# A change to a kernel

A Trainium2 kernel in raw Bass. Each change is traced through the code before it is run; then its result is given, and at the end why.

## The inputs

From the reference program:

~~~python
kernel_name = 'mk_perceiver_d2_seqx_r4_2e2080'
~~~

The reference program's inputs, by name, type and shape:

~~~text
x: float32 [1, 256, 512]
ctx_2048: float32 [1, 4096, 512]
L0_xattn_Wq: float32 [512, 512]
L0_xattn_Wk: float32 [512, 512]
L0_xattn_Wv: float32 [512, 512]
L0_attn_Wq: float32 [512, 512]
L0_attn_bq: float32 [512]
L0_attn_Bq: float32 [16, 512]
L0_attn_Aq: float32 [512, 16]
L0_attn_Wk: float32 [512, 512]
L0_attn_bk: float32 [512]
L0_attn_Bk: float32 [16, 512]
L0_attn_Ak: float32 [512, 16]
L0_attn_Wv: float32 [512, 512]
L0_attn_bv: float32 [512]
L0_attn_Bv: float32 [16, 512]
L0_attn_Av: float32 [512, 16]
L0_attn_Wo: float32 [512, 512]
L0_attn_bo: float32 [512]
L0_attn_Bo: float32 [16, 512]
L0_attn_Ao: float32 [512, 16]
L0_ffn_gate_w: float32 [16, 512]
L0_ffn_w_gate: float32 [16, 512, 352]
L0_ffn_w_up: float32 [16, 512, 352]
L0_ffn_w_down: float32 [16, 352, 512]
L0_ffn_ws_gate: float32 [512, 704]
L0_ffn_ws_up: float32 [512, 704]
L0_ffn_ws_down: float32 [704, 512]
L1_xattn_wq: float32 [512, 512]
L1_xattn_bq: float32 [512]
L1_xattn_wkv: float32 [1024, 512]
L1_xattn_bkv: float32 [1024]
L1_xattn_wp: float32 [512, 512]
L1_xattn_bp: float32 [512]
L1_attn_wq: float32 [512, 512]
L1_attn_wk: float32 [512, 128]
L1_attn_wv: float32 [512, 128]
L1_attn_wo: float32 [512, 512]
L1_ffn_wg: float32 [32, 512]
L1_ffn_w1: float32 [32, 512, 192]
L1_ffn_v1: float32 [32, 512, 192]
L1_ffn_w2: float32 [32, 192, 512]
~~~

## The kernel

This version passes the check below. Parts that the changes do not touch are left out, as marked.

~~~python
from contextlib import ExitStack
import concourse.bass as bass
import numpy as np
from concourse import mybir
F32 = mybir.dt.float32
F32R = mybir.dt.float32r
F16 = mybir.dt.float16
BF16 = mybir.dt.bfloat16
I32 = mybir.dt.int32
ALU = mybir.AluOpType
ACT = mybir.ActivationFunctionType
AX = mybir.AxisListType.X
P = 128
D = 512
NC = D // P
L = 256
NT = L // P
M = 4096
MT = M // P
# ... lines 20 to 23 left out
def stage_setup(nc, ctx, A):
# ... lines 25 to 27 left out
    g.xnT = ctx.enter_context(nc.sbuf_tensor("x_norm_T", [P, NC, L], F32))
    g.ident = ctx.enter_context(nc.sbuf_tensor("ident", [P, P], F32))
    g.ident16 = ctx.enter_context(nc.sbuf_tensor("ident16", [P, P], F16))
    g.ones = ctx.enter_context(nc.sbuf_tensor("ones", [P, P], F32))
    g.zeros = ctx.enter_context(nc.sbuf_tensor("zeros", [P, 512], BF16))
    g.neg_half = ctx.enter_context(nc.sbuf_tensor("neg_half", [P, 64], F32))
    g.psum = ctx.enter_context(nc.psum_tensor("psum", [P, 8, 512], F32))
    g.bank = [g.psum[:, i, :] for i in range(8)]
    g.norms = 0
    g.step, g.var_ready, g.rstd_ready, g.normed, g.turned = (
        ctx.enter_context(nc.semaphore("norm_" + n)) for n in ("step", "var_ready", "rstd_ready", "normed", "turned"))
    loaded = ctx.enter_context(nc.semaphore("x_loaded"))
    cleared = ctx.enter_context(nc.semaphore("ident_cleared"))
    made = ctx.enter_context(nc.semaphore("ident_made"))
    with nc.semaphore("first_of_stages") as first:
# ... lines 43 to 45 left out
        def _(sp):
            sp.dma_start(g.x[:, :, :], A["x"]).then_inc(loaded, 16)
            sp.wait_ge(loaded, 16)
# ... lines 49 to 70 left out
            def _(sp):
                if i:
                    sp.sem_clear(g.stage_semaphores)
                prefetch(sp)
# ... lines 75 to 90 left out
            def _(pool):
                pool.wait_ge(g.var_ready, i + 1)
                pool.tensor_tensor(rstd[:, :], veps[:, :], g.neg_half[:, 0:NT], ALU.pow).then_inc(g.rstd_ready, 1)
# ... lines 94 to 103 left out
            def _(act):
                act.wait_ge(g.turned, 2 * i + 2)
                act.activation(g.xnT[:, 2:4, :].rearrange("p c n -> p (c n)"), g.bank[1][:, :], ACT.Copy)
# ... lines 107 to 110 left out
        def _(sp):
            sp.dma_start(out, g.x[:, :, :]).then_inc(stored, 16)
            sp.wait_ge(stored, 16)
# ... lines 114 to 118 left out
class WeightSplit:
    def __init__(self, nc, ctx, tag, src, raw, hi, lo):
        self.src, self.raw, self.hi, self.lo = src, raw, hi, lo
        self.loaded = [ctx.enter_context(nc.semaphore(f"{tag}loaded{c}")) for c in range(NC)]
# ... lines 123 to 132 left out
def product3(pe, out, a, b, start, stop):
    pe.matmul(out, a[0], b[0], start=start, stop=False, skip_group_check=True)
    pe.matmul(out, a[1], b[0], start=False, stop=False, skip_group_check=True)
    return pe.matmul(out, a[0], b[1], start=False, stop=stop, skip_group_check=True)
RSQRT_STEPS = 10
# ... lines 138 to 149 left out
def stage_cross0(nc, g, A):
    with ExitStack() as ctx:
        def sb(name, shape, dt):
            return ctx.enter_context(nc.sbuf_tensor("x0_" + name, shape, dt))
        def sem(name):
            return ctx.enter_context(nc.semaphore("x0_" + name))
# ... lines 156 to 158 left out
        SLOTS = 4
        K_STEPS = RSQRT_STEPS + 2
# ... lines 161 to 171 left out
        def prefetch(sp):
# ... lines 173 to 217 left out
        def turns(eng, body, rounds=MT // SLOTS - 1):
            for half in range(2):
                at = half * MT
# ... lines 221 to 228 left out
        with nc.Block() as block:
# ... lines 230 to 240 left out
            def _(pool):
                pool.memset(vals[:, :, :, XHD:XHD + 1], 1.0).then_inc(consts_ready, 1)
            @block.tensor
            def _(pe):
# ... lines 245 to 275 left out
                def weigh(n, s, grp):
                    pe.wait_ge(probs_ready, 4 * n + grp + 1 + 2)
                    for q in range(4):
                        at = (q % 2) * 2 * L + (q // 2) * L
# ... lines 280 to 312 left out
                def body(n, s, at):
                    half = half_of(at)
# ... lines 315 to 397 left out
            def _(dve):
# ... lines 399 to 409 left out
                def norm_two(n):
                    count = n * (K_STEPS // 2)
# ... lines 412 to 418 left out
                def stack(n, s):
# ... lines 420 to 448 left out
                count = NT + 1 + RSQRT_STEPS
# ... lines 450 to 490 left out
            def _(act):
                for b in range(2):
                    act.activation(oT[:, 4 + 2 * b:6 + 2 * b, :].rearrange("p a n -> p (a n)"), acc[b],
                                   ACT.Copy).then_inc(oT_ready, 1)
# ... lines 495 to 520 left out
def attention_core(nc, g, tag, pairs, scale, q_of, k_of, pv_of, mask, outT):
    LAG, TAKE_LAG, S_BANKS, SLOTS = 4, 2, 4, 5
    items = pairs * NT
    with ExitStack() as ctx:
        def sb(name, shape, dt):
            return ctx.enter_context(nc.sbuf_tensor(tag + name, shape, dt))
        def sem(name):
            return ctx.enter_context(nc.semaphore(tag + name))
# ... lines 529 to 539 left out
        with nc.Block() as block:
            @block.tensor
            def _(pe):
# ... lines 543 to 553 left out
                def values(p):
                    pe.wait_ge(probsT_ready, NT * p + NT)
                    for v, a, kt, o, start in pv_of(p):
                        last = pe.matmul(o, v, probsT[:, p % 2, kt, a, :], start=start, stop=True,
                                         skip_group_check=True)
# ... lines 559 to 571 left out
            def _(dve):
                def scores_of(i):
                    return g.bank[i % S_BANKS][:, :].rearrange("p (a k) -> p a k", a=2)
                def hide(i):
# ... lines 576 to 614 left out
            def _(pool):
                for i in range(items):
                    pool.wait_ge(inverse_ready, i + 1)
                    pool.tensor_scalar(probs[:, i % SLOTS, 0, :], probs[:, i % SLOTS, 0, :],
                                       inverse[:, i, 0:1], None, ALU.mult).then_inc(probs_a_ready, 1)
# ... lines 620 to 645 left out
A_H, A_HD, RANK, LORA = 16, 32, 16, 0.5
def stage_attn0(nc, g, A):
    with ExitStack() as ctx:
        def sb(name, shape, dt):
            return ctx.enter_context(nc.sbuf_tensor("a0_" + name, shape, dt))
        def sem(name):
            return ctx.enter_context(nc.semaphore("a0_" + name))
        names = "qkvo"
        w = [sb("w" + n, [P, NC, D], F32) for n in names]
        down = sb("down", [P, NC, 4, RANK], F32)
        up = sb("up", [RANK + 1, 4, D], F32)
# ... lines 657 to 665 left out
        def prefetch(sp):
            sp.dma_start(down[:, :, :, :], A["a0_down"]).then_inc(down_loaded, 16)
            sp.dma_start(up[:, :, :], A["a0_up"]).then_inc(up_loaded, 16)
            for n in (1, 0, 2, 3):
                sp.dma_start(w[n][:, :, :], A["a0_w" + names[n] + "T"]).then_inc(w_loaded[n], 16)
# ... lines 671 to 673 left out
            def _(pool):
                pool.memset(low[:, :, :], 1.0).then_inc(low_cleared, 1)
                pool.memset(k_pad[:, :, :], 0.0).then_inc(pad_cleared, 1)
# ... lines 677 to 752 left out
            def _(dve):
                dve.wait_ge(low2, 1)
                dve.tensor_scalar(low[0:RANK, 3, :], g.bank[0][0:RANK, 0:L], LORA, None,
                                  ALU.mult).then_inc(low2_made, 1)
                for t in range(NT):
                    dve.wait_ge(out_done, t + 1)
                    dve.tensor_tensor(g.x[:, t, :], g.x[:, t, :], g.bank[2 + t][:, :], ALU.add)
B_H, B_HD, B_KV = 32, 16, 8
def stage_attn1(nc, g, A):
    with ExitStack() as ctx:
        def sb(name, shape, dt):
            return ctx.enter_context(nc.sbuf_tensor("a1_" + name, shape, dt))
        def sem(name):
            return ctx.enter_context(nc.semaphore("a1_" + name))
# ... lines 767 to 779 left out
        def prefetch(sp):
            for dst, name, s in ((wk, "a1_wk", wk_loaded), (wq, "a1_wq", wq_loaded), (wv, "a1_wv", wv_loaded),
                                 (wo, "a1_wo", wo_loaded)):
                sp.dma_start(dst[:, :, :], A[name]).then_inc(s, 16)
            sp.dma_start(rows[:, :], A["rows16"]).then_inc(rows_loaded, 16)
# ... lines 785 to 787 left out
            def _(pool):
                pool.memset(v[:, :, :, :, :].rearrange("p t h s d -> p (t h s d)"), 0.0).then_inc(v_cleared, 1)
                pool.memset(mask[:, :, :].rearrange("p t n -> p (t n)"), 0.0).then_inc(mask_cleared, 1)
                pool.wait_ge(mask_cleared, 1)
                for t in range(NT):
                    pool.affine_select(out=mask[:, t, :], in_=mask[:, t, :], compare_op=ALU.is_ge, fill=-1e10,
                                       base=-P * t, pattern=[[1, L]], channel_multiplier=-1)
# ... lines 795 to 811 left out
            def _(dve):
                dve.wait_ge(rows_loaded, 16)
                dve.wait_ge(k_done, 1)
                for h in range(0, B_H // 2):
                    m, j = h // 8, h % 8
                    dve.tensor_scalar(k_pad[:, h, :], g.bank[6 + m // 2][:, (m % 2) * L:(m % 2 + 1) * L],
                                      rows[:, j:j + 1], None, ALU.mult)
# ... lines 819 to 856 left out
            def _(dve):
                for t in range(NT):
                    dve.wait_ge(out_done, t + 1)
                    dve.tensor_tensor(g.x[:, t, :], g.x[:, t, :], g.bank[2 + t][:, :], ALU.add)
Y_H, Y_HD = 16, 32
Y_PAIRS = Y_H // 2
QMAX = 127.0
def round_to_grid(dve, tiles, grid, per_grid, done, count):
    T = range(len(tiles))
    def col(a, i):
        return a[:, i:i + 1]
    for step, run in enumerate((
            lambda i: dve.tensor_reduce(col(grid, i), tiles[i], AX, ALU.max, apply_absolute_value=True),
            lambda i: dve.tensor_scalar(col(grid, i), col(grid, i), 1.0 / QMAX, 1e-8, ALU.mult, ALU.max),
            lambda i: dve.reciprocal(col(per_grid, i), col(grid, i)),
            lambda i: dve.tensor_scalar(tiles[i], tiles[i], col(per_grid, i), ROUND, ALU.mult, ALU.add),
            lambda i: dve.tensor_scalar(tiles[i], tiles[i], ROUND + QMAX, ROUND - QMAX, ALU.min, ALU.max),
# ... lines 874 to 881 left out
def stage_cross1(nc, g, A):
    with ExitStack() as ctx:
        def sb(name, shape, dt, c=ctx):
            return c.enter_context(nc.sbuf_tensor("x1_" + name, shape, dt))
        def sem(name):
            return ctx.enter_context(nc.semaphore("x1_" + name))
# ... lines 888 to 890 left out
        bias = sb("bias", [P, 2, NC], F32)
# ... lines 892 to 902 left out
        with ExitStack() as c1:
# ... lines 904 to 917 left out
            def prefetch(sp):
# ... lines 919 to 927 left out
                def _(pool):
                    pool.memset(q_hi[:, :, :].bitcast(F32), 0.0).then_inc(pads_cleared, 1)
                    for c in range(NC):
                        kv.rest(pool, c)
# ... lines 932 to 997 left out
        with ExitStack() as c2:
# ... lines 999 to 1009 left out
            def turns(eng, body):
                with eng.Fori(0, CHUNKS // 2 - 1) as i:
                    body(2 * i, 0, True, True)
                    body(2 * i + 1, 1, True, True)
                body(CHUNKS - 2, 0, True, False)
                body(CHUNKS - 1, 1, False, False)
# ... lines 1016 to 1052 left out
                    def body(k, u, prep, more):
                        if prep:
                            for s in range(2):
                                low(2 * k + 2 + s, s, 1 - u)
# ... lines 1057 to 1116 left out
                    def body(k, u, prep, more):
                        if prep:
                            act.wait_ge(scores_ready, 32 * k + 1)
                            for s in range(2):
                                for w in range(UNITS):
                                    take(2 * k + 2 + s, s, 1 - u, w, 16 * (k + 1))
# ... lines 1123 to 1160 left out
        with nc.sbuf_tensor("x1_peak", [P, NT, Y_H], F32) as peak, nc.sbuf_tensor("x1_peakT", [Y_H, L], F32R) as peakT:
            peak_found, peak_turned, peak_taken, peak_placed = (
                sem(n) for n in ("peak_found", "peak_turned", "peak_taken", "peak_placed"))
            with nc.Block() as block:
                @block.vector
                def _(dve):
                    dve.tensor_reduce(peak[:, :, :], peaks[:, :, :, :], AX, ALU.max).then_inc(peak_found, 1)
                    dve.wait_ge(peak_turned, 1)
                    dve.tensor_scalar(peakT[:, :], g.bank[0][0:Y_H, 0:L], -1.0, None, ALU.mult).then_inc(peak_taken, 1)
                @block.tensor
                def _(pe):
                    for b in g.bank[4:8]:
                        pe.matmul(b[:, :], g.zeros[:, 0:P], g.zeros[:, :], start=True, stop=False,
                                  skip_group_check=True)
# ... lines 1175 to 1179 left out
                def _(pool):
                    pool.memset(k_stack[3 * Y_HD:3 * Y_HD + 1, 0, :, :].bitcast(F32), 1.0)
                @block.scalar
                def _(act):
                    act.activation(k_stack[3 * Y_HD:3 * Y_HD + 1, 1, :, :].rearrange("p h (a n) -> p (h a) n", n=P),
                                   g.ones[3 * Y_HD:3 * Y_HD + 1, :].unsqueeze(1).to_broadcast([1, 2 * Y_H, P]),
                                   ACT.Copy)
                @block.sync
                def _(sp):
                    load_keys(sp, 0, 0)
                    sp.wait_ge(peak_taken, 1)
                    sp.dma_start(q_stack[3 * Y_HD:3 * Y_HD + 1, :, :].bitcast(F32), peakT[:, :].bitcast(F32)).then_inc(peak_placed, 16)
                    load_keys(sp, 1, 1)
                    sp.wait_ge(peak_placed, 16)
        with ExitStack() as c4:
# ... lines 1195 to 1202 left out
            def turns(eng, body):
# ... lines 1204 to 1209 left out
            with nc.Block() as block:
                @block.sync
                def _(sp):
                    with sp.Fori(0, MT // 4 - 1) as i:
                        for s in range(2):
                            sp.wait_ge(s_ready, 16 * (2 * i + s) + 16)
                            load_keys(sp, 2 * i + s + 2, s)
# ... lines 1217 to 1222 left out
                    def body(T, v, first, prep):
                        if prep:
                            pool.wait_ge(pv_done, 8 * T + RING)
                            fetch(T + 1, 1 - v % 2)
# ... lines 1227 to 1256 left out
                def _(pe):
                    def add_up(p, src):
                        for a in range(2):
                            h = 2 * p + a
                            grp, q = h // 4, (h % 4 + 2) % 4
                            last = pe.matmul(g.bank[6 + grp // 2][32 * q:32 * q + 32, (grp % 2) * L:(grp % 2 + 1) * L],
                                             g.ones[:, 0:32], src[:, p, a * L:(a + 1) * L], start=False, stop=False,
                                             skip_group_check=True)
# ... lines 1265 to 1275 left out
                    def body(T, v, first, prep):
# ... lines 1277 to 1279 left out
                        for p in range(0, Y_PAIRS, 2):
# ... lines 1281 to 1289 left out
                            if p == LAG:
                                pe.wait_ge(v_ready, T + 1)
# ... lines 1292 to 1298 left out
                    pe.sem_inc(pv_done, RING)
# ... lines 1300 to 1307 left out
        with ExitStack() as c5:
# ... lines 1309 to 1317 left out
            (bv_loaded, bp_loaded, acc_taken, turned, inverted, divided, biased, step, rounded, o_turned, o_taken,
             projected) = (sem("f_" + n) for n in (
                 "bv_loaded", "bp_loaded", "acc_taken", "turned", "inverted", "divided", "biased", "step",
                 "rounded", "o_turned", "o_taken", "projected"))
            with nc.Block() as block:
                @block.sync
                def _(sp):
                    sp.dma_start(bv[:, :], A["x1_bv"]).then_inc(bv_loaded, 16)
                    sp.dma_start(bp[:, :], A["x1_bp"]).then_inc(bp_loaded, 16)
                @block.scalar
                def _(act):
                    for dst, b in ((oT, 4), (sT, 6)):
                        for i in range(2):
                            act.activation(dst[:, 2 * i:2 * i + 2, :].rearrange("p a n -> p (a n)"),
                                           g.bank[b + i][:, :], ACT.Copy).then_inc(acc_taken, 1)
                    for b in range(2):
                        act.wait_ge(o_turned, b + 1)
                        act.activation(oqT[:, 2 * b:2 * b + 2, :].rearrange("p c n -> p (c n)"), g.bank[4 + b][:, :],
                                       ACT.Copy).then_inc(o_taken, 1)
# ... lines 1337 to 1361 left out
                def _(dve):
                    for t in range(NT):
                        dve.wait_ge(turned, t + 1)
                        sums = g.bank[2 + t][:, :].rearrange("p (g j d) -> p g j d", g=4, j=4)
                        dve.reciprocal(inv[:, t, :, :], sums[:, :, :, 0]).then_inc(inverted, 1)
# ... lines 1367 to 1369 left out
                        for j in (0, 2):
                            dve.tensor_tensor(o4[:, :, j:j + 2, :], v4[:, :, j:j + 2, :],
                                              inv[:, t, :, 2 - j:4 - j].unsqueeze(3).to_broadcast([P, 4, 2, Y_HD]),
                                              ALU.mult).then_inc(divided, 1)
                    dve.wait_ge(bv_loaded, 16)
                    for t in range(NT):
                        dve.wait_ge(divided, 2 * t + 2)
                        dve.tensor_tensor(o[:, t, :], o[:, t, :], bv[:, :], ALU.add).then_inc(biased, 1)
                    dve.wait_ge(biased, NT)
                    round_to_grid(dve, [o[:, t, :] for t in range(NT)], grid, per_grid, step, 0)
                    dve.sem_inc(rounded, 1)
# ... lines 1381 to 1383 left out
def stage_moe(nc, g, A, tag, experts, best, hidden, shared, normalise):
    total = experts + shared
    widths = [min(P, hidden - f) for f in range(0, hidden, P)]
    FC = len(widths)
    FULL = sum(w == P for w in widths)
    PACKED = widths[-1] <= P // 2
# ... lines 1390 to 1392 left out
    PAD = 8 - best
    with ExitStack() as ctx:
        def sb(name, shape, dt, c=ctx):
            return c.enter_context(nc.sbuf_tensor(tag + name, shape, dt))
        def sem(name):
            return ctx.enter_context(nc.semaphore(tag + name))
        x_hi = sb("x_hi", [P, NC, L], F32R)
        x_lo = sb("x_lo", [P, NC, L], F32R)
        route = sb("route", [P, NT, total], F32)
        gu_raw = sb("gu_raw", [P, 2, NC, 2 * hidden], F32)
        gu_hi = sb("gu_hi", [P, 2, NC, 2 * hidden], F32R)
        gu_lo = sb("gu_lo", [P, 2, NC, 2 * hidden], F32R)
        dn_raw = sb("dn_raw", [P, 2, FC, D], F32)
        dn_hi = sb("dn_hi", [P, 2, FC, D], F32R)
        dn_lo = sb("dn_lo", [P, 2, FC, D], F32R)
        gate = sb("gate", [P, NC, experts], F32)
        scores = sb("scores", [P, NT, experts + PAD], F32)
        marked = sb("marked", [P, NT, experts + PAD], F32)
        top = sb("top", [P, NT, 8], F32)
        stat = sb("stat", [P, NT, 4], F32)
        gate_loaded, logits_ready, shift_ready, exps_ready, step, x_rounded, x_split = (sem(n) for n in (
            "gate_loaded", "logits_ready", "shift_ready", "exps_ready", "step", "x_rounded", "x_split"))
        logits = [g.bank[6 + t][:, 0:experts] for t in range(NT)]
        silu = sb("silu", [P, FC, L], F32)
        h = sb("h", [P, FC, L], F32)
        h_hi = sb("h_hi", [P, 2, FC, L], F32R)
        h_lo = sb("h_lo", [P, 2, FC, L], F32R)
        gu_loaded = [sem("gu_loaded0"), sem("gu_loaded1")]
        dn_loaded = [sem("dn_loaded0"), sem("dn_loaded1")]
        gu_rounded, w_rounded, gu_split, w_split, gu_done, silu_ready, h_ready, h_rounded, h_split, y_done, y_added = (
            sem(n) for n in ("gu_rounded", "w_rounded", "gu_split", "w_split", "gu_done", "silu_ready", "h_ready",
                             "h_rounded", "h_split", "y_done", "y_added"))
        part_split = sem("part_split")
        LOADS = 2 if FULL < FC else 1
        AHEAD = {2: ((0, 1, 2), (3,)), 3: ((0, 1), (2,), (3,))}[FC]
        gu_bank, y_bank = g.bank[0:FC], g.bank[4:8]
        def load_up(sp, e, u):
            sp.dma_start(gu_raw[:, u, :, :], A[tag + "gu"][e]).then_inc(gu_loaded[u], 16)
        def load_down(sp, e, u):
            d = A[tag + "down"][e]
            sp.dma_start(dn_raw[:, u, 0:FULL, :],
                         d[0:FULL * P].rearrange("(f p) n -> p f n", p=P)).then_inc(dn_loaded[u], 16)
            if FULL < FC:
                sp.dma_start(dn_raw[rows[-1], u, FULL, :], d[FULL * P:hidden]).then_inc(dn_loaded[u], 16)
        def prefetch(sp):
            sp.dma_start(gate[:, :, :], A[tag + "gate"]).then_inc(gate_loaded, 16)
            for e in range(2):
                load_up(sp, e, e)
                load_down(sp, e, e)
        stage_layernorm(nc, g, "ln_" + tag, prefetch)
        def turns(eng, body):
            with eng.Fori(0, total // 2 - 1) as i:
                body(2 * i, 0, True, True)
                body(2 * i + 1, 1, True, True)
            body(total - 2, 0, True, False)
            body(total - 1, 1, False, False)
        with nc.Block() as block:
            @block.sync
            def _(sp):
                with sp.Fori(0, total // 2 - 1) as i:
                    for u in range(2):
                        sp.wait_ge(gu_split, NC * (2 * i + u) + NC)
# ... lines 1455 to 1462 left out
            def _(act):
                def round_up(u, c):
                    act.activation(gu_hi[:, u, c, :], gu_raw[:, u, c, :], ACT.Copy).then_inc(gu_rounded, 1)
                def round_down(u, loaded):
                    act.wait_ge(dn_loaded[u], loaded)
                    for dst, src in zip(down_parts(dn_hi, u), down_parts(dn_raw, u)):
                        last = act.activation(dst, src, ACT.Copy)
                    last.then_inc(w_rounded, 1)
                def activate(e, f):
                    act.wait_ge(gu_done, FC * e + f + 1)
                    act.wait_ge(h_ready, FC * e + f + 1)
                    act.activation(silu[rows[f], f, :], gu_bank[f][0:widths[f], 0:L],
                                   ACT.Silu).then_inc(silu_ready, 1)
                act.activation(x_hi[:, :, :], g.xnT[:, :, :], ACT.Copy).then_inc(x_rounded, 1)
                act.wait_ge(gu_loaded[0], 16)
                for c in range(NC):
                    round_up(0, c)
                act.wait_ge(shift_ready, 1)
                for t in range(NT):
                    act.activation(scores[:, t, 0:experts], logits[t], ACT.Exp,
                                   bias=stat[:, t, 0:1], accum_out=stat[:, t, 1:2]).then_inc(exps_ready, 1)
                round_down(0, 16 * LOADS)
                act.wait_ge(gu_loaded[1], 16)
# ... lines 1486 to 1490 left out
                def body(e, u, prep, more):
                    if more:
                        act.wait_ge(gu_loaded[u], 8 * (e - u) + 32)
                        act.wait_ge(gu_done, FC * e + FC)
# ... lines 1495 to 1500 left out
                    if more:
                        act.wait_ge(y_done, 2 * e + 2)
# ... lines 1503 to 1505 left out
            def _(pool):
                def split_down(e, u):
                    pool.wait_ge(w_rounded, e + 1)
                    parts = list(zip(down_parts(dn_lo, u), down_parts(dn_raw, u), down_parts(dn_hi, u)))
                    for k, (lo, raw, hi) in enumerate(parts):
                        pool.tensor_tensor(lo, raw, hi.bitcast(F32), ALU.subtract).then_inc(part_split, 1)
                        pool.wait_ge(part_split, len(parts) * e + k + 1)
                    pool.sem_inc(w_split, 1)
                def body(e, u, prep, more):
                    if more:
                        split_down(e + 2, u)
# ... lines 1517 to 1520 left out
            def _(dve):
                def after(ins, n):
                    ins.then_inc(step, 1)
                    dve.wait_ge(step, n)
                    return n + 1
                def find_maximum():
# ... lines 1527 to 1531 left out
                    dve.wait_ge(logits_ready, 1)
                    for t in range(NT):
                        n = after(dve.tensor_reduce(top[:, t, 0:1], logits[t], AX, ALU.max), n)
                    dve.tensor_scalar(stat[:, :, 0:1], top[:, :, 0:1], -1.0, None, ALU.mult).then_inc(shift_ready, 1)
                    return n
                def route_tokens(n):
                    dve.wait_ge(exps_ready, NT)
# ... lines 1539 to 1551 left out
                def split_up(e, u, c):
                    dve.wait_ge(gu_rounded, NC * e + c + 1)
                    dve.tensor_tensor(gu_lo[:, u, c, :], gu_raw[:, u, c, :], gu_hi[:, u, c, :].bitcast(F32),
                                      ALU.subtract).then_inc(gu_split, 1)
                def hide(e, u, f):
                    r = rows[f]
                    ups = gu_bank[f][r, 0:L] if PACKED and f == FC - 1 else gu_bank[f][r, L:2 * L]
                    dve.wait_ge(silu_ready, FC * e + f + 1)
                    dve.tensor_tensor(h[r, f, :], silu[r, f, :], ups, ALU.mult).then_inc(h_ready, 1)
                    dve.wait_ge(h_ready, FC * e + f + 1 + FC)
                    dve.tensor_copy(h_hi[r, u, f, :], h[r, f, :]).then_inc(h_rounded, 1)
                    dve.wait_ge(h_rounded, FC * e + f + 1)
                    dve.tensor_tensor(h_lo[r, u, f, :], h[r, f, :], h_hi[r, u, f, :].bitcast(F32),
                                      ALU.subtract).then_inc(h_split, 1)
                def add(e, u, t):
                    dve.wait_ge(y_done, 2 * e + t + 1)
                    dve.scalar_tensor_tensor(out=g.x[:, t, :], in0=y_bank[2 * u + t][:, :],
                                             scalar=route[:, t, bass.ds(e, 1)], in1=g.x[:, t, :], op0=ALU.mult,
                                             op1=ALU.add).then_inc(y_added, 1)
                dve.sem_inc(h_ready, FC)
                dve.sem_inc(y_added, 4)
                dve.wait_ge(x_rounded, 1)
                dve.tensor_tensor(x_lo[:, :, :], g.xnT[:, :, :], x_hi[:, :, :].bitcast(F32),
                                  ALU.subtract).then_inc(x_split, 1)
                for c in range(NC):
                    split_up(0, 0, c)
                n = find_maximum()
                for c in range(NC):
                    split_up(1, 1, c)
                route_tokens(n)
                for f in range(FC):
                    hide(0, 0, f)
                def body(e, u, prep, more):
                    for f in range(FC):
                        if more:
                            for c in AHEAD[f]:
                                split_up(e + 2, u, c)
                        if prep:
                            hide(e + 1, 1 - u, f)
                    for t in range(NT):
                        dve.wait_ge(y_added, 2 * e + t + 3)
                        add(e, u, t)
                turns(dve, body)
            @block.tensor
            def _(pe):
                def up(e, u):
                    for f, w in enumerate(widths):
                        if f == 0:
                            pe.wait_ge(gu_split, NC * e + NC)
                        if not (isinstance(e, int) and e == 0):
                            pe.wait_ge(h_ready, FC * e + f + 1)
                        if PACKED and f == FC - 1:
                            parts = [(0, 2 * w, 2 * f * P)]
                        elif PACKED:
                            parts = [(half, w, (2 * f + half) * P) for half in range(2)]
                        else:
                            parts = [(half, w, half * hidden + f * P) for half in range(2)]
                        for half, wide, at in parts:
                            o = gu_bank[f][0:wide, half * L:(half + 1) * L]
                            for c in range(NC):
                                last = product3(pe, o, [b[:, u, c, at:at + wide] for b in (gu_hi, gu_lo)],
                                                [b[:, c, :] for b in (x_hi, x_lo)], c == 0, c == NC - 1)
                        last.then_inc(gu_done, 1)
                def down(e, u):
                    pe.wait_ge(w_split, e + 1)
                    pe.wait_ge(h_split, FC * e + FC)
                    for t in range(NT):
                        pe.wait_ge(y_added, 2 * e + t + 1)
                        for f in range(FC):
                            last = product3(pe, y_bank[2 * u + t][:, :],
                                            [b[rows[f], u, f, t * P:(t + 1) * P] for b in (h_hi, h_lo)],
                                            [b[rows[f], u, f, :] for b in (dn_hi, dn_lo)], f == 0, f == FC - 1)
                        last.then_inc(y_done, 1)
                pe.wait_ge(gate_loaded, 16)
                for t in range(NT):
                    for c in range(NC):
                        last = pe.matmul(logits[t], g.xnT[:, c, t * P:(t + 1) * P],
                                         gate[:, c, :], start=(c == 0), stop=(c == NC - 1))
                last.then_inc(logits_ready, 1)
                pe.wait_ge(x_split, 1)
                up(0, 0)
                def body(e, u, prep, more):
                    if prep:
                        up(e + 1, 1 - u)
                    down(e, u)
                turns(pe, body)
# ... lines 1638 to 1644 stand in the diff
    with ExitStack() as ctx:
        g = stage_setup(nc, ctx, A)
        for name in stages:
            STAGES[name](nc, g, A)
        stage_finish(nc, ctx, g, out)
def chunked(w):
    return np.ascontiguousarray(w.reshape(-1, P, w.shape[-1]).transpose(1, 0, 2))
def lay_out(inputs):
    a = {k: np.asarray(v) for k, v in inputs.items()}
    ctx_rows = a["ctx_2048"][0]
    out = {
        "x": np.ascontiguousarray(a["x"][0].reshape(NT, P, D).transpose(1, 0, 2)),
        "ctxT": np.ascontiguousarray(ctx_rows.reshape(MT, P, NC, P).transpose(0, 3, 2, 1).reshape(MT, P, D)),
        "x0_wqT": chunked(a["L0_xattn_Wq"].T),
    }
    kv = np.concatenate([a["L0_xattn_Wk"], a["L0_xattn_Wv"]], axis=0)
    wk, wv = kv[0::2], kv[1::2]
    out["x0_wkvT"] = chunked(np.concatenate([w[D // 2 * half:D // 2 * (half + 1)] for half in range(2)
                                             for w in (wk, wv)], axis=0).T)
    out["a0_down"] = np.ascontiguousarray(np.stack([chunked(a[f"L0_attn_B{n}"].T) for n in "qkvo"], axis=2))
    out["a0_up"] = np.ascontiguousarray(np.stack(
        [np.concatenate([a[f"L0_attn_A{n}"].T, a[f"L0_attn_b{n}"][None]], axis=0) for n in "qkvo"], axis=1))
    for n in "qkvo":
        out[f"a0_w{n}T"] = chunked(a[f"L0_attn_W{n}"].T)
    out["a1_wq"] = chunked(a["L1_attn_wq"])
    wk = a["L1_attn_wk"].reshape(D, B_KV, 1, B_HD)
    out["a1_wk"] = chunked(np.broadcast_to(wk, (D, B_KV, B_H // B_KV, B_HD)).reshape(D, D))
    out["a1_wv"] = chunked(a["L1_attn_wv"])
    out["a1_wo"] = chunked(a["L1_attn_wo"])
    out["rows16"] = np.ascontiguousarray(np.repeat(np.eye(8, dtype=np.float32), B_HD, axis=0))
    out["ctxT2"] = np.ascontiguousarray(ctx_rows.reshape(MT // 2, 2 * P, NC, P).transpose(0, 3, 2, 1))
    out["x1_wq"] = chunked(a["L1_xattn_wq"])
    out["x1_wp"] = chunked(a["L1_xattn_wp"])
    out["x1_wkvT"] = chunked(a["L1_xattn_wkv"].T)
    out["x1_bias"] = np.ascontiguousarray(
        np.stack([a["L1_xattn_bq"], a["L1_xattn_bkv"][:D]]).reshape(2, NC, P).transpose(2, 0, 1))
    out["x1_bv"] = np.ascontiguousarray(np.broadcast_to(a["L1_xattn_bkv"][None, D:], (P, D)))
    out["x1_bp"] = np.ascontiguousarray(a["L1_xattn_bp"][None])
    def experts(tag, gate, wg, wu, wd):
        out[tag + "gate"] = chunked(gate.T)
        gu = np.concatenate([wg, wu], axis=2)
        rest = wg.shape[2] % P
        if rest <= P // 2:
            gu = np.concatenate([w[:, :, f:f + P] for f in range(0, wg.shape[2], P) for w in (wg, wu)], axis=2)
        out[tag + "gu"] = np.ascontiguousarray(gu.reshape(gu.shape[0], NC, P, -1).transpose(0, 2, 1, 3))
        out[tag + "down"] = np.ascontiguousarray(wd)
    def halves(w, axis):
        return np.stack(np.split(w, 2, axis=axis))
    experts("m0_", a["L0_ffn_gate_w"],
# ... lines 1694 to 1700 stand in the diff
    from concourse.bass_utils import run_bass_kernel_spmd
    arrays = {f"in_{name}": array for name, array in lay_out(inputs).items()}
    nc = bacc.Bacc("TRN2", target_bir_lowering=False, num_devices=1)
    A = {name[3:]: nc.dram_tensor(name, array.shape, mybir.dt.from_np(array.dtype), kind="ExternalInput").ap()
         for name, array in arrays.items()}
    out = nc.dram_tensor("out", (P, NT, D), F32, kind="ExternalOutput").ap()
    perceiver(nc, A, out)
    result = run_bass_kernel_spmd(nc, [arrays], core_ids=[0])
    return np.asarray(result.results[0]["out"]).transpose(1, 0, 2).reshape(1, L, D)
~~~

## The check

Each version is built for the chip and then run in the instruction-level simulator with its race detector on. The run must end, and the outputs must be finite and agree with the reference within bounds. A version can fail by a data race, a semaphore race, a deadlock, NaN or inf, wrong values, a read of memory that it has not written, or a refusal by the build. The simulator fills memory that was never written with NaN and refuses most reads of bytes that still belong to an earlier tile.

## Change 1, to the kernel above

~~~diff
--- before.py
+++ after.py
@@ -1638,7 +1638,276 @@
 def stage_moe0(nc, g, A):
     stage_moe(nc, g, A, "m0_", 16, 2, 352, 2, False)
 def stage_moe1(nc, g, A):
-    stage_moe(nc, g, A, "m1_", 32, 8, 192, 0, True)
+    tag, E, BEST, H = "m1_", 32, 8, 192
+    PAIRS, FC, REST = E // 2, 3, H - P
+    with ExitStack() as ctx:
+        def sb(name, shape, dt):
+            return ctx.enter_context(nc.sbuf_tensor(tag + name, shape, dt))
+        def sem(name):
+            return ctx.enter_context(nc.semaphore(tag + name))
+        route_dram = nc.dram_tensor("m1_route_dram", (E, L), F32, kind="Internal").ap()
+        x_hi = sb("x_hi", [P, NC, L], F32R)
+        x_lo = sb("x_lo", [P, NC, L], F32R)
+        gu_raw = sb("gu_raw", [P, 2, NC, 2 * H], F32)
+        gu_hi = sb("gu_hi", [P, 2, 2, NC, 2 * H], F32R)
+        gu_lo = sb("gu_lo", [P, 2, 2, NC, 2 * H], F32R)
+        dn_raw = sb("dn_raw", [P, FC, D], F32)
+        dn_hi = sb("dn_hi", [P, 2, FC, D], F32R)
+        dn_lo = sb("dn_lo", [P, 2, FC, D], F32R)
+        weight = sb("weight", [P, PAIRS, FC, L], F32)
+        gate = sb("gate", [P, NC, E], F32)
+        scores = sb("scores", [P, NT, E], F32)
+        marked = sb("marked", [P, NT, E], F32)
+        route = sb("route", [P, NT, E], F32)
+        routeT = sb("routeT", [E, L], F32)
+        top = sb("top", [P, NT, 8], F32)
+        stat = sb("stat", [P, NT, 4], F32)
+        silu = sb("silu", [P, FC, L], F32)
+        h = sb("h", [P, FC, L], F32)
+        hw = sb("hw", [P, FC, L], F32)
+        h_hi = sb("h_hi", [P, 2, FC, L], F32R)
+        h_lo = sb("h_lo", [P, 2, FC, L], F32R)
+        (gate_loaded, logits_ready, shift_ready, exps_ready, step, x_rounded, x_split, route_ready, route_turned,
+         route_taken, route_stored) = (sem(n) for n in (
+             "gate_loaded", "logits_ready", "shift_ready", "exps_ready", "step", "x_rounded", "x_split",
+             "route_ready", "route_turned", "route_taken", "route_stored"))
+        weight_loaded = [sem(f"weight_loaded{n}") for n in range(3)]
+        gu_loaded = [sem("gu_loaded0"), sem("gu_loaded1")]
+        (dn_loaded, gu_rounded, gu_split, gu_done, silu_ready, h_ready, scaled, h_rounded, h_split, dn_rounded, dn_split,
+         y_done) = (sem(n) for n in ("dn_loaded", "gu_rounded", "gu_split", "gu_done", "silu_ready", "h_ready",
+                                     "scaled", "h_rounded", "h_split", "dn_rounded", "dn_split", "y_done"))
+        gu_bank, y_bank, logits_bank, route_bank = g.bank[0:4], g.bank[4:6], g.bank[6], g.bank[7]
+        logits = [logits_bank[:, t * E:(t + 1) * E] for t in range(NT)]
+        chunk_of = [[0, 2], [1, 2]]
+        rows_of = [[slice(0, P), slice(0, REST)], [slice(0, P), slice(REST, P)]]
+        gate_rows = [slice(REST, P), slice(0, REST)]
+        def load_up(sp, k, j):
+            sp.dma_start(gu_raw[:, j, :, :], A[tag + "gu"][2 * k + j]).then_inc(gu_loaded[j], 16)
+        def load_down(sp, k):
+            sp.dma_start(dn_raw[:, :, :], A[tag + "down"][k]).then_inc(dn_loaded, 16)
+        def load_weight(sp, group):
+            k0, k1 = WEIGHT_GROUPS[group]
+            pairs = route_dram[2 * k0:2 * k1, :].rearrange("(k j) n -> k j n", j=2)
+            sp.dma_start(weight[:, k0:k1, 0:2, :],
+                         pairs.unsqueeze(0).to_broadcast([P, k1 - k0, 2, L])).then_inc(weight_loaded[group], 16)
+            for j in range(2):
+                sp.dma_start(weight[rows_of[j][1], k0:k1, 2, :],
+                             pairs[:, j, :].unsqueeze(0).to_broadcast([REST, k1 - k0, L])).then_inc(weight_loaded[group], 16)
+        WEIGHT_GROUPS = ((0, 1), (1, 4), (4, PAIRS))
+        def prefetch(sp):
+            sp.dma_start(gate[:, :, :], A[tag + "gate"]).then_inc(gate_loaded, 16)
+            for j in range(2):
+                load_up(sp, 0, j)
+            load_down(sp, 0)
+        stage_layernorm(nc, g, "ln_" + tag, prefetch)
+        def turns(eng, body):
+            body(0, 0, 0)
+            with eng.Fori(0, PAIRS // 2 - 2) as i:
+                body(2 * i + 1, 1, 1)
+                body(2 * i + 2, 0, 1)
+            for k in range(PAIRS - 3, PAIRS):
+                body(k, k % 2, k)
+        with nc.Block() as block:
+            @block.sync
+            def _(sp):
+                for j in range(2):
+                    sp.wait_ge(gu_split, j + 1)
+                    load_up(sp, 1, j)
+                sp.wait_ge(route_taken, 1)
+                sp.dma_start(route_dram, routeT[:, :]).then_inc(route_stored, 16)
+                sp.wait_ge(route_stored, 16)
+                load_weight(sp, 0)
+                sp.wait_ge(gu_split, 3)
+                load_up(sp, 2, 0)
+                load_weight(sp, 1)
+                sp.wait_ge(gu_split, 4)
+                load_up(sp, 2, 1)
+                sp.wait_ge(dn_split, 1)
+                load_down(sp, 1)
+                load_weight(sp, 2)
+                def body(k, u, at):
+                    if at + 3 < PAIRS:
+                        for j in range(2):
+                            sp.wait_ge(gu_split, 2 * k + j + 5)
+                            load_up(sp, k + 3, j)
+                    if at + 2 < PAIRS:
+                        sp.wait_ge(dn_split, k + 2)
+                        load_down(sp, k + 2)
+                body(0, 0, 0)
+                with sp.Fori(0, PAIRS // 2 - 2) as i:
+                    body(2 * i + 1, 1, 1)
+                    body(2 * i + 2, 0, 1)
+                body(PAIRS - 3, 1, PAIRS - 3)
+            @block.scalar
+            def _(act):
+                def round_up(k, u, j):
+                    act.wait_ge(gu_loaded[j], 16 * k + 16)
+                    act.activation(gu_hi[:, u, j, :, :], gu_raw[:, j, :, :], ACT.Copy).then_inc(gu_rounded, 1)
+                def round_down(k, u):
+                    act.wait_ge(dn_loaded, 16 * k + 16)
+                    act.activation(dn_hi[:, u, :, :], dn_raw[:, :, :], ACT.Copy).then_inc(dn_rounded, 1)
+                def activate(k, j):
+                    for f in range(2):
+                        count = 4 * k + 2 * j + f + 1
+                        src = gu_bank[2 * j][:, 0:L] if f == 0 else gu_bank[2 * j + 1][gate_rows[j], 0:L]
+                        act.wait_ge(gu_done, count)
+                        act.wait_ge(h_ready, count)
+                        act.activation(silu[rows_of[j][f], chunk_of[j][f], :], src, ACT.Silu).then_inc(silu_ready, 1)
+                def round_hidden(k, u):
+                    act.wait_ge(scaled, k + 1)
+                    act.wait_ge(y_done, k + 1)
+                    act.activation(h_hi[:, u, :, :], hw[:, :, :], ACT.Copy).then_inc(h_rounded, 1)
+                act.activation(x_hi[:, :, :], g.xnT[:, :, :], ACT.Copy).then_inc(x_rounded, 1)
+                round_up(0, 0, 0)
+                act.wait_ge(shift_ready, 1)
+                for t in range(NT):
+                    act.activation(scores[:, t, :], logits[t], ACT.Exp,
+                                   bias=stat[:, t, 0:1], accum_out=stat[:, t, 1:2]).then_inc(exps_ready, 1)
+                round_up(0, 0, 1)
+                activate(0, 0)
+                round_up(1, 1, 0)
+                activate(0, 1)
+                act.wait_ge(route_turned, 1)
+                act.activation(routeT[:, :], route_bank[0:E, 0:L], ACT.Copy).then_inc(route_taken, 1)
+                round_up(1, 1, 1)
+                round_down(0, 0)
+                round_hidden(0, 0)
+                def body(k, u, at):
+                    for j in range(2):
+                        if at + 2 < PAIRS:
+                            act.wait_ge(gu_done, 4 * k + 2 * j + 2)
+                            round_up(k + 2, u, j)
+                        if at + 1 < PAIRS:
+                            activate(k + 1, j)
+                    if at + 1 < PAIRS:
+                        act.wait_ge(y_done, k + 2)
+                        round_down(k + 1, 1 - u)
+                        round_hidden(k + 1, 1 - u)
+                turns(act, body)
+            @block.vector
+            def _(dve):
+                def after(ins, n):
+                    ins.then_inc(step, 1)
+                    dve.wait_ge(step, n)
+                    return n + 1
+                def find_maximum():
+                    n = 1
+                    dve.wait_ge(logits_ready, 1)
+                    for t in range(NT):
+                        n = after(dve.tensor_reduce(top[:, t, 0:1], logits[t], AX, ALU.max), n)
+                    dve.tensor_scalar(stat[:, :, 0:1], top[:, :, 0:1], -1.0, None, ALU.mult).then_inc(shift_ready, 1)
+                    return n
+                def route_tokens(n):
+                    dve.wait_ge(exps_ready, NT)
+                    n = after(dve.reciprocal(stat[:, :, 2:3], stat[:, :, 1:2]), n)
+                    for t in range(NT):
+                        s = scores[:, t, :]
+                        n = after(dve.tensor_scalar(s, s, stat[:, t, 2:3], None, ALU.mult), n)
+                        n = after(dve.max(top[:, t, :], s), n)
+                        n = after(dve.match_replace(marked[:, t, :], top[:, t, :], s, -1.0), n)
+                        r = route[:, t, :]
+                        n = after(dve.scalar_tensor_tensor(out=r, in0=marked[:, t, :], scalar=0.0, in1=s,
+                                                           op0=ALU.is_lt, op1=ALU.mult), n)
+                        n = after(dve.tensor_reduce(stat[:, t, 3:4], r, AX, ALU.add), n)
+                        n = after(dve.reciprocal(stat[:, t, 3:4], stat[:, t, 3:4]), n)
+                        dve.tensor_scalar(r, r, stat[:, t, 3:4], None, ALU.mult).then_inc(route_ready, 1)
+                def split_up(k, u, j):
+                    dve.wait_ge(gu_rounded, 2 * k + j + 1)
+                    dve.tensor_tensor(gu_lo[:, u, j, :, :], gu_raw[:, j, :, :], gu_hi[:, u, j, :, :].bitcast(F32),
+                                      ALU.subtract).then_inc(gu_split, 1)
+                def split_down(k, u):
+                    dve.wait_ge(dn_rounded, k + 1)
+                    dve.tensor_tensor(dn_lo[:, u, :, :], dn_raw[:, :, :], dn_hi[:, u, :, :].bitcast(F32),
+                                      ALU.subtract).then_inc(dn_split, 1)
+                def hide(k, j):
+                    for f in range(2):
+                        r, c = rows_of[j][f], chunk_of[j][f]
+                        ups = gu_bank[2 * j][:, L:2 * L] if f == 0 else gu_bank[2 * j + 1][r, 0:L]
+                        dve.wait_ge(silu_ready, 4 * k + 2 * j + f + 1)
+                        dve.tensor_tensor(h[r, c, :], silu[r, c, :], ups, ALU.mult).then_inc(h_ready, 1)
+                def weigh(k, u):
+                    dve.wait_ge(h_ready, 4 * k + 8)
+                    dve.tensor_tensor(hw[:, :, :], h[:, :, :],
+                                      weight[:, bass.ds(k, 1), :, :].rearrange("p k f n -> p (k f) n"),
+                                      ALU.mult).then_inc(scaled, 1)
+                def split_hidden(k, u):
+                    dve.wait_ge(h_rounded, k + 1)
+                    dve.tensor_tensor(h_lo[:, u, :, :], hw[:, :, :], h_hi[:, u, :, :].bitcast(F32),
+                                      ALU.subtract).then_inc(h_split, 1)
+                dve.sem_inc(h_ready, 4)
+                dve.sem_inc(y_done, 2)
+                dve.wait_ge(x_rounded, 1)
+                dve.tensor_tensor(x_lo[:, :, :], g.xnT[:, :, :], x_hi[:, :, :].bitcast(F32),
+                                  ALU.subtract).then_inc(x_split, 1)
+                split_up(0, 0, 0)
+                n = find_maximum()
+                split_up(0, 0, 1)
+                route_tokens(n)
+                hide(0, 0)
+                split_up(1, 1, 0)
+                hide(0, 1)
+                split_up(1, 1, 1)
+                split_down(0, 0)
+                dve.wait_ge(weight_loaded[0], 48)
+                weigh(0, 0)
+                split_hidden(0, 0)
+                def body(k, u, at):
+                    for j in range(2):
+                        if at + 2 < PAIRS:
+                            split_up(k + 2, u, j)
+                        if at + 1 < PAIRS:
+                            hide(k + 1, j)
+                    if at + 1 < PAIRS:
+                        split_down(k + 1, 1 - u)
+                        dve.wait_ge(weight_loaded[1 if at == 0 else 2], 48)
+                        weigh(k + 1, 1 - u)
+                        split_hidden(k + 1, 1 - u)
+                turns(dve, body)
+                for t in range(NT):
+                    dve.wait_ge(y_done, PAIRS + 2)
+                    dve.tensor_tensor(g.x[:, t, :], g.x[:, t, :], y_bank[t], ALU.add)
+            @block.tensor
+            def _(pe):
+                def up(k, u, j):
+                    pe.wait_ge(gu_split, 2 * k + j + 1)
+                    for f in range(2):
+                        pe.wait_ge(h_ready, 4 * k + 2 * j + f + 1)
+                        for half in range(2 - f):
+                            at = (2 * f + half) * P
+                            for c in range(NC):
+                                last = product3(pe, gu_bank[2 * j + f][:, half * L:(half + 1) * L],
+                                                [b[:, u, j, c, at:at + P] for b in (gu_hi, gu_lo)],
+                                                [b[:, c, :] for b in (x_hi, x_lo)], c == 0, c == NC - 1)
+                        last.then_inc(gu_done, 1)
+                def down(k, u):
+                    pe.wait_ge(dn_split, k + 1)
+                    pe.wait_ge(h_split, k + 1)
+                    for t in range(NT):
+                        for f in range(FC):
+                            last = product3(pe, y_bank[t], [b[:, u, f, t * P:(t + 1) * P] for b in (h_hi, h_lo)],
+                                            [b[:, u, f, :] for b in (dn_hi, dn_lo)], False, False)
+                    last.then_inc(y_done, 1)
+                pe.wait_ge(gate_loaded, 16)
+                for t in range(NT):
+                    for c in range(NC):
+                        last = pe.matmul(logits[t], g.xnT[:, c, t * P:(t + 1) * P], gate[:, c, :],
+                                         start=(c == 0), stop=(c == NC - 1))
+                last.then_inc(logits_ready, 1)
+                for b in y_bank:
+                    pe.matmul(b, g.zeros[:, 0:P], g.zeros[:, :], start=True, stop=False, skip_group_check=True)
+                pe.wait_ge(x_split, 1)
+                up(0, 0, 0)
+                up(0, 0, 1)
+                pe.wait_ge(route_ready, NT)
+                for t in range(NT):
+                    last = pe.transpose(route_bank[0:E, t * P:(t + 1) * P], route[:, t, :], g.ident[:, :])
+                last.then_inc(route_turned, 1)
+                def body(k, u, at):
+                    if at + 1 < PAIRS:
+                        for j in range(2):
+                            up(k + 1, 1 - u, j)
+                    down(k, u)
+                turns(pe, body)
 STAGES = {"x0": stage_cross0, "a0": stage_attn0, "m0": stage_moe0,
           "x1": stage_cross1, "a1": stage_attn1, "m1": stage_moe1}
 def perceiver(nc, A, out, stages=tuple(STAGES)):
@@ -1694,7 +1963,14 @@
             np.concatenate([a["L0_ffn_w_gate"], halves(a["L0_ffn_ws_gate"], 1)]),
             np.concatenate([a["L0_ffn_w_up"], halves(a["L0_ffn_ws_up"], 1)]),
             np.concatenate([a["L0_ffn_w_down"], halves(a["L0_ffn_ws_down"], 0)]))
-    experts("m1_", a["L1_ffn_wg"], a["L1_ffn_w1"], a["L1_ffn_v1"], a["L1_ffn_w2"])
+    out["m1_gate"] = chunked(a["L1_ffn_wg"].T)
+    wg, wu, wd = a["L1_ffn_w1"], a["L1_ffn_v1"], a["L1_ffn_w2"]
+    rest = np.stack([wu[:, :, P:], wg[:, :, P:]], axis=2)
+    rest[1::2] = rest[1::2, :, ::-1]
+    gu = np.concatenate([wg[:, :, :P], wu[:, :, :P], rest.reshape(rest.shape[0], D, -1)], axis=2)
+    out["m1_gu"] = np.ascontiguousarray(gu.reshape(gu.shape[0], NC, P, -1).transpose(0, 2, 1, 3))
+    out["m1_down"] = np.ascontiguousarray(np.stack(
+        [wd[0::2, :P], wd[1::2, :P], np.concatenate([wd[0::2, P:], wd[1::2, P:]], axis=1)], axis=2))
     return out
 def kernel(**inputs):
     import concourse.bacc as bacc
~~~

### Trace

1. The diff, hunk by hunk.
 - `stage_moe1` is rewritten: experts go in 16 pairs, with `gu_raw/gu_hi/gu_lo` as [P, .., NC, 384], and `dn_*` with FC=3 chunks.
 - Routing goes through `route`, a PE transpose into bank 7, `routeT`, DRAM `m1_route_dram`, and broadcast DMAs into `weight` [P,16,3,256].
 - PSUM: gate/up in banks 0-3, output in 4-5, logits in 6, route in 7.
 - 28 semaphores are named.
 - `lay_out` builds `m1_gate`, `m1_gu` and `m1_down` itself.

2. Layout. `rest` is [32,512,2,64], holding up then gate; odd experts are flipped, and numpy copies the overlapping assignment safely. The concatenation is 128+128+128=384 columns, and `at = (2 * f + half) * P` gives 0, 128, 256. For j=0 the third block puts up in rows 0-63 and gate in 64-127; `gate_rows[0]` is 64:128 and `rows_of[0][1]` is 0:64. For j=1 gate is 0:64 and up 64:128. Both agree. `m1_down` is [16,128,3,512], chunk 2 stacking the even remainder over the odd one, as `chunk_of` and `rows_of` have it. The ACT shift between partitions 64 and 0 starts on quadrants; the old packed path also read rows 0.. into `rows[f]`.

3. Space, per partition: x 8192, gu 12288+49152, dn 6144+24576, weight 49152, gate 512, small routing about 1900, silu/h/hw 9216, h_hi/h_lo 12288. That is about 173 KB, plus about 15 KB of globals. The Trainium skill gives about 208 KiB usable, so more than 20 KiB remains for layer-norm scratch.

4. Up weights. `gu_split` reaches 2k+j+1 at split(k,j). Loads of pair 1 wait for j+1; pair 2 for 3 and 4; `load_up(sp, k + 3, j)` for 2k+j+5, which is split(k+2,j). Each split followed both the ACT read and its own read, so `gu_raw` is free, and only one load per `gu_loaded[j]` is in flight. Is `gu_hi[u,j]` still read by PE? `gu_done >= 4k+2j+2` covers up(k,j) before round_up(k+2). `gu_lo` follows through `gu_rounded`. Closed.

5. Gate/up banks. `h_ready` is seeded with 4, so hide(k,j,f) brings it to 4k+2j+f+5. up(k+1) waits for exactly that count, and activate(k+1) does too before overwriting `silu`. ACT reads a bank after `gu_done`; DVE reads it after `silu_ready`; PE rewrites it after `h_ready`. In bank 2j the second half's start clears the bits of a finished first half, harmless since its sum is complete. No two engines meet in a bank.

6. Down weights. load_down(1) waits for `dn_split` 1, load_down(k+2) for k+2. `y_done` is seeded with 2, so down(k) makes it k+3. round_down(k+1) waits for k+2, which is down(k-1), the last reader of slot 1-u. round_hidden(k) waits for k+1, which is down(k-2). `h_lo` and `dn_lo` inherit this through `h_rounded` and `dn_rounded`.
 Could the seed and PE's increments meet the same wait? PE's first increment follows `dn_split`, a DVE increment after the seed on that queue, so the order is fixed.

7. Hidden values. weigh(k) waits for `h_ready` 4k+8, all four hides, which together write every row of all three chunks. `hw` is overwritten by weigh(k+1) after split_hidden(k), itself behind `h_rounded`, so the ACT reader has finished. `h` is overwritten by hide(k+1) after split_hidden(k) too: its wait for `h_rounded` follows ACT's wait for `scaled`, so weigh's read of `h` has finished.

8. Output banks. Each y bank gets a zeros matmul with start=True, setting bits across all 512 columns on 128 partitions. All later `product3` calls use start False and add, with no second start in banks 4 or 5. The final add waits for `PAIRS + 2` = 18, and down(15) gives 18.

9. Routing. logits[1] starts in bank 6 after logits[0] is complete on the same PE queue; DVE and ACT reads are separated by `logits_ready` and `shift_ready`. E=32 needs no padding for the top eight. The two fp32 transposes write 32x128 each into bank 7; ACT copies after `route_turned`; SP stores after `route_taken` and waits `route_stored` 16 before reading DRAM. The weight DMAs reduce to three dims (partition, pair, run); source repetition is allowed by the Trainium skill. Three DMAs of 16 give 48, and every wait is for 48. weigh(0) uses group 0; weigh(1) waits for group 1; weigh(2) on wait for group 2, with group 1 already met.

10. Deadlock at the prologue? SP waits `gu_split` 1, 2, then `route_taken`. DVE gives both before `route_tokens`. ACT reaches `route_turned` after activate(0,1), which needs only up(0,0,1) and the `h_ready` seed. PE's transposes need `route_ready` 2, free of hides. round_up(1,1,1) needs the load SP issued after `gu_split` 2. `gu_split` 3 needs only round_up(1,1,0). Then `dn_split` 1 comes before DVE's weight wait. No cycle.

11. Loop ends. Body 0, six trips covering k=1..12, then 13, 14, 15. SP loads up pairs 3..15 at k=0..12, and down 2..15 at k=0..13. A middle trip, k=6: up(7) waits `gu_split` 15 and 16, `h_ready` 29..32; down(6) waits `dn_split` 7; ACT waits `y_done` 8, given by down(5). Since PE runs up(7) then down(6), and ACT's round_down(7) needs only down(5), progress continues. At k=14 no split is asked for; k=15 only runs down(15).

12. The riskiest new access is the reuse of the `dn_hi`/`h_hi` slots under the continuously accumulating output banks; `act.wait_ge(y_done, k + 2)` closes it. The DRAM round trip is closed by `sp.wait_ge(route_stored, 16)`. No fault was found; remaining doubt is the builder's treatment of the internal DRAM tensor and broadcasts. The forecast is a pass.

Verdict before the run: it passes the check (chance of passing: 87 in 100).

### Result

The version passed the check. It also gave the right result on a Trainium2 chip.

## Why change 1 passed

A near version failed with a semaphore race:

~~~text
SemaphoreRace: DVE (I-10765) waits for semaphore $115 m1_weight_loaded >= 48, which can be met by SP (I-10405) (incremented it to 16), SP (I-10406) (incremented it to 32), SP (I-10407) (incremented it to 48) and also by SP (I-10410) (incremented it to 64), SP (I-10411) (incremented it to 80), SP (I-10412) (incremented it to 96): on hardware the wait may pass after either.
~~~

From that version to this one:

~~~diff
--- before.py
+++ after.py
@@ -1669,7 +1669,8 @@
         h_lo = sb("h_lo", [P, 2, FC, L], F32R)
         (gate_loaded, logits_ready, shift_ready, exps_ready, step, x_rounded, x_split, route_ready, route_turned,
-         route_taken, route_stored, weight_loaded) = (sem(n) for n in (
+         route_taken, route_stored) = (sem(n) for n in (
              "gate_loaded", "logits_ready", "shift_ready", "exps_ready", "step", "x_rounded", "x_split",
-             "route_ready", "route_turned", "route_taken", "route_stored", "weight_loaded"))
+             "route_ready", "route_turned", "route_taken", "route_stored"))
+        weight_loaded = [sem(f"weight_loaded{n}") for n in range(3)]
         gu_loaded = [sem("gu_loaded0"), sem("gu_loaded1")]
         (dn_loaded, gu_rounded, gu_split, gu_done, silu_ready, h_ready, scaled, h_rounded, h_split, dn_rounded, dn_split,
@@ -1685,11 +1686,12 @@
         def load_down(sp, k):
             sp.dma_start(dn_raw[:, :, :], A[tag + "down"][k]).then_inc(dn_loaded, 16)
-        def load_weight(sp, k0, k1):
+        def load_weight(sp, group):
+            k0, k1 = WEIGHT_GROUPS[group]
             pairs = route_dram[2 * k0:2 * k1, :].rearrange("(k j) n -> k j n", j=2)
             sp.dma_start(weight[:, k0:k1, 0:2, :],
-                         pairs.unsqueeze(0).to_broadcast([P, k1 - k0, 2, L])).then_inc(weight_loaded, 16)
+                         pairs.unsqueeze(0).to_broadcast([P, k1 - k0, 2, L])).then_inc(weight_loaded[group], 16)
             for j in range(2):
                 sp.dma_start(weight[rows_of[j][1], k0:k1, 2, :],
-                             pairs[:, j, :].unsqueeze(0).to_broadcast([REST, k1 - k0, L])).then_inc(weight_loaded, 16)
+                             pairs[:, j, :].unsqueeze(0).to_broadcast([REST, k1 - k0, L])).then_inc(weight_loaded[group], 16)
         WEIGHT_GROUPS = ((0, 1), (1, 4), (4, PAIRS))
         def prefetch(sp):
@@ -1715,13 +1717,13 @@
                 sp.dma_start(route_dram, routeT[:, :]).then_inc(route_stored, 16)
                 sp.wait_ge(route_stored, 16)
-                load_weight(sp, *WEIGHT_GROUPS[0])
+                load_weight(sp, 0)
                 sp.wait_ge(gu_split, 3)
                 load_up(sp, 2, 0)
-                load_weight(sp, *WEIGHT_GROUPS[1])
+                load_weight(sp, 1)
                 sp.wait_ge(gu_split, 4)
                 load_up(sp, 2, 1)
                 sp.wait_ge(dn_split, 1)
                 load_down(sp, 1)
-                load_weight(sp, *WEIGHT_GROUPS[2])
+                load_weight(sp, 2)
                 def body(k, u, at):
                     if at + 3 < PAIRS:
@@ -1847,5 +1849,5 @@
                 split_up(1, 1, 1)
                 split_down(0, 0)
-                dve.wait_ge(weight_loaded, 48)
+                dve.wait_ge(weight_loaded[0], 48)
                 weigh(0, 0)
                 split_hidden(0, 0)
@@ -1858,5 +1860,5 @@
                     if at + 1 < PAIRS:
                         split_down(k + 1, 1 - u)
-                        dve.wait_ge(weight_loaded, 48 * (2 if at == 0 else 3))
+                        dve.wait_ge(weight_loaded[1 if at == 0 else 2], 48)
                         weigh(k + 1, 1 - u)
                         split_hidden(k + 1, 1 - u)
~~~

The easiest place to break was the three-part broadcast load of `weight`. `load_weight(sp, 0)` issues three DMAs of 16. SP then waits only for `gu_split` 3, which DVE gives before its first weight wait, and issues `load_weight(sp, 1)`. Both groups can therefore be in flight when DVE waits before `weigh(0, 0)`.

The near version counted them on one semaphore. The message says I-10765's wait for 48 could be met by I-10405 to I-10407 (to 48) and also by I-10410 to I-10412 (64 to 96). The deciding rule is on the Trainium skill's DMA page: engines finish independently, so increments of a later DMA in flight can fill the count of an earlier one. `weigh` could then read weights that have not landed.

This version keeps a semaphore per group: `weight_loaded = [sem(f"weight_loaded{n}") for n in range(3)]`. Each gets exactly 3 × 16 = 48, and both waits ask for 48, so a wait passes only when its whole group has landed. `weight_loaded[1 if at == 0 else 2]` matches `WEIGHT_GROUPS`: pair 0 uses group 0, pairs 1 to 3 group 1, pairs 4 to 15 group 2. Pairs 2 and 3 follow the group 1 wait on the same DVE queue.

The sharing of `dn_loaded` stays safe because `load_down` waits for `dn_split` first, leaving one load in flight.

The trace in hindsight. Step 9 decided it: "Three DMAs of 16 give 48, and every wait is for 48", counted per group. It did not say why the groups need separate semaphores, although two groups can be in flight together.

Two statements in step 11 are false. "At k=14 no split is asked for": `at + 1 < PAIRS` holds at 14, so `split_down(15)` and `split_hidden(15)` run; only `split_up` stops. "ACT's round_down(7) needs only down(5)": it also waits `dn_loaded` 128, from a load behind `dn_split` 7. Neither affects the finding.

The result settles step 12's doubt about the internal DRAM tensor and the broadcasts: the build took both, and the output was right in the simulator and on a chip.

To carry over. When a change loads a buffer in groups of DMAs and waits for each group, check whether a later group can be issued both before the earlier group's wait has passed and before the earlier group has landed; if so, give each group its own semaphore or order the later issue after one of the two.
